# A change to a kernel

A Trainium2 kernel in raw Bass. Each change is traced through the code before it is run; then its result is given, and at the end why.

## The inputs

From the reference program:

~~~python
kernel_name = 'mk_decoder_postln_d1_seqx_r8_0944d7'
~~~

The reference program's inputs, by name, type and shape:

~~~text
x: float32 [4, 256, 256]
ctx_1024: float32 [4, 256, 128]
L0_attn_wq: float32 [256, 256]
L0_attn_bq: float32 [256]
L0_attn_wk: float32 [256, 256]
L0_attn_bk: float32 [256]
L0_attn_wv: float32 [256, 256]
L0_attn_bv: float32 [256]
L0_attn_wg: float32 [256, 256]
L0_attn_bg: float32 [256]
L0_attn_wo: float32 [256, 256]
L0_attn_bo: float32 [256]
L0_attn_gn_w: float32 [256]
L0_attn_gn_b: float32 [256]
L0_attn_gamma: float32 [16]
L0_xattn_in_proj_w: float32 [256, 128]
L0_xattn_conv_w: float32 [256, 4]
L0_xattn_conv_b: float32 [256]
L0_xattn_x_proj_w: float32 [40, 256]
L0_xattn_dt_proj_w: float32 [256, 8]
L0_xattn_dt_proj_b: float32 [256]
L0_xattn_A_log: float32 [256, 16]
L0_xattn_D: float32 [256]
L0_ffn_Wg: float32 [8, 256]
L0_ffn_W1: float32 [896, 256]
L0_ffn_W2: float32 [256, 896]
L0_ffn_W3: float32 [896, 256]
L0_ffn_A1: float32 [8, 32, 256]
L0_ffn_B1: float32 [8, 896, 32]
L0_ffn_A2: float32 [8, 32, 896]
L0_ffn_B2: float32 [8, 256, 32]
L0_ffn_A3: float32 [8, 32, 256]
L0_ffn_B3: float32 [8, 896, 32]
~~~

## The kernel

This version passes the check below. Parts that the changes do not touch are left out, as marked.

~~~python
import concourse.bass as bass
from concourse import mybir
from contextlib import ExitStack
B, S, H = 4, 256, 256
P = 128
NT, NH2 = S // P, H // P
HEADS, DH = 16, 16
GH = P // DH
DI, DS, DR, DC = 256, 16, 8, 4
E, R, F = 8, 32, 896
FM = F // P
EPS = 1e-5
NR = 2 * E + 4
UN = 2
UNITS = 2 * DS // UN
CONSTS = 20 + E
VEC = {}
_at = 0
for _n, _w in (("bq", 2), ("bk", 2), ("bg", 2), ("gnw", 2), ("gnb", 2), ("cw", 2 * DC), ("cb", 2),
               ("dtb", 2), ("D", 2), ("alog", 2 * DS)):
    VEC[_n] = (_at, _at + _w)
    _at += _w
NVEC = _at
FFW = {}
_at = 0
for _n, _w in (("A1", 2 * 256), ("A3", 2 * 256), ("A2", FM * 256), ("W2", FM * H), ("B2", 2 * H)):
    FFW[_n] = (_at, _at + _w)
    _at += _w
NFFW = _at
SPLIT = ("W1", "W3", "B1", "B3")
BLOCK = F // 2
BLOCKS = len(SPLIT) * 2 * F // BLOCK
PER_W = 2 * F // BLOCK
SPLIT_ORDER = list(range(2 * PER_W)) + list(range(3 * PER_W, 4 * PER_W)) + list(range(2 * PER_W, 3 * PER_W))
FF_PIECES = [("W1",), ("W3",), ("A1", "A3"), (), ("A2",), (), ("W2",), ("B2",)]
PER = dict(
    x_in=16, xn_in=16, ctx_in=16, bc_out=16, b_in0=64, b_in1=64, c_in0=64, c_in1=64, y_out=16,
    gen_filled=21,
    conv_in=3, conv_step=6, conv_tanh=1, u_ready=1, dbl_ready=1, dt_parts=4, dt_exp=1, dt_log=1, dt_step=4,
    du_ready=1, decay_ready=2 * DS, drive_ready=UNITS, state_ready=UNITS, out_ready=UNITS, part_ready=UNITS,
    y_init=2, y_part=UNITS, yT_ready=1,
    q_ready=2, qm_ready=8, qd_ready=1, k_ready=2, gate_lin=2, gate_tanh=1, gate_ready=1, v_ready=4, kd_ready=1,
    kv_ready=1, sc_ready=8, av_done=8, gn_step=12, gn_pow=1, ro_lin=2, ro_ready=1, xb_ready=1,
    r1_ready=7, r1_pow=1, r1_shift=1, r2_shift=1, x1_ready=2, z_tanh=1, r2_ready=8, r2_pow=1, x2_ready=2, x2T_ready=2,
    lg_ready=1, lg_exp=1, rt_step=24,
    xf_filled=20, a_filled=2, rtT_ready=1, mk_ready=2, rw_ready=1, keep_ready=1, mk1_ready=1,
    xl_ready=1, am_ready=4, amh_ready=4, aml_ready=2, aml_pool=2,
    th_ready=14, s_ready=14, q3_ready=14, xs_ready=14, xsum_ready=7, xs_used=14, xsum_used=7,
    a2_ready=3, down_done=1, r3_ready=7, r3_pow=1, y_ready=2,
)
GIVEN = ("xs_used", "xsum_used", "xsum_ready", "r3_ready", "a2_ready", "xs_ready", "s_ready", "q3_ready", "y_out")
READ = dict(IN=("conv_in", 3), Q=("q_ready", 2), K=("k_ready", 2), V=("v_ready", 4), DBL=("dbl_ready", 1),
            KN=("kd_ready", 1), DT=("dt_parts", 4), GATE=("gate_lin", 2), KV=("kv_ready", 1))
FIRST = ("IN", "Q", "DBL", "DT", "K", "V", "KN", "GATE", "KV")
LATER = ("IN", "Q", "K", "V", "DBL", "KN", "DT", "GATE", "KV")
GEN_END = [("sc_ready", i + 1) for i in range(8)] + [("gn_step", 6), ("gn_step", 9), ("r1_ready", 1), ("r2_ready", 2)]
G_SC = len(LATER)
(G_MEAN, G_VAR, G_OUT, G_Y) = range(G_SC + 8, G_SC + 12)
def order(b):
    return FIRST if isinstance(b, int) else LATER
MAIN = [(0, 0), (1, 0), (0, 1), (1, 1), (2, 0), (3, 0), (2, 1), (3, 1), (4, 0), (5, 0), (4, 1), (5, 1), (6, 0), (6, 1)]
XF = [("xl_ready", 1), ("lg_ready", 1), ("rtT_ready", 1), ("mk_ready", 1), ("mk_ready", 2), ("rw_ready", 1)] + [("q3_ready", n + 1) for n in range(len(MAIN))]
X_X2, X_LG, X_RT, X_MK, X_MD, X_RW, X_MAIN = range(7)
XF_BANK = [1, 0, 2, 0, 2, 0] + [(m + 1) % 2 for m, _ in MAIN]
SPLITS = {0: 0, 1: 2, 2: 4, 3: 6, 7: 8, 9: 10, 11: 12, 12: 14}
SCANS = [[0], [1], [2], [3, 4], [5], [6], [7], [8, 9], [10], [11, 12], [13, 14], [15], [], []]
PARTS = ((0, 0), (0, 1), (1, 0))
AM_ORDER = [0, 2, 1, 3]
LAG = 2
def decoder_layer(nc, x, xT, ctxT, vec, rows, gamma, wattn, wssm, wdt, wroute, wff, wsp, out):
    f32 = mybir.dt.float32
    f32r = mybir.dt.float32r
    ALU = mybir.AluOpType
    ACT = mybir.ActivationFunctionType
    AX = mybir.AxisListType
    with ExitStack() as ctx:
        def sb(name, *shape, dtype=f32):
            return ctx.enter_context(nc.sbuf_tensor(name, list(shape), dtype))
        def ps(name, *shape):
            return ctx.enter_context(nc.psum_tensor(name, list(shape), f32))
        pow_dram = nc.dram_tensor("pow_dram", (HEADS, P, 2 * P), f32, kind="Internal").ap()
        bc_dram = nc.dram_tensor("bc_dram", (B, 2 * DS, S), f32, kind="Internal").ap()
        vec_sb = sb("vec_sb", P, NVEC)
        rows_sb = sb("rows_sb", P, 2, H)
        bv_row, bo_row = (rows_sb[:, i, :] for i in range(2))
        wattn_sb = sb("wattn_sb", P, 5, 2, H)
        wq, wk, wv, wg, wo = (wattn_sb[:, i] for i in range(5))
        wssm_sb = sb("wssm_sb", P, DI + 2 * (DR + 2 * DS))
        w_in = wssm_sb[:, 0:DI]
        w_xp = wssm_sb[:, DI:].rearrange("p (j r) -> p j r", j=2)
        wdt_sb = sb("wdt_sb", DR, DI)
        wroute_sb = sb("wroute_sb", P, 2, E)
        wff_sb = sb("wff_sb", P, NFFW)
        def ffw(name, t):
            a, b_ = FFW[name]
            return wff_sb[:, a:b_].rearrange("p (t n) -> p t n", t=t)
        A1, A3, B2 = (ffw(n, 2) for n in ("A1", "A3", "B2"))
        A2, W2 = ffw("A2", FM), ffw("W2", FM)
        def v_(name):
            a, b_ = VEC[name]
            return vec_sb[:, a:b_]
        wsplit = sb("wsplit", P, 2, len(SPLIT), 2, F, dtype=f32r)
        ident = sb("ident", P, P)
        headblk = sb("headblk", P, P)
        headavg = sb("headavg", P, P)
        bgh = sb("bgh", P, 2)
# ... lines 107 to 135 left out
        xn_sb = sb("xn_sb", P, NT, H)
        q_sb = sb("q_sb", P, 2, S)
        qm = sb("qm", P, 2, 4, P)
        qd = sb("qd", P, 2, P)
        kT = sb("kT", P, 2, S)
# ... lines 141 to 217 left out
        sem = {n: ctx.enter_context(nc.semaphore(n)) for n in PER}
        for n in ("w_vec", "w_rows", "w_gamma", "w_attn", "w_ssm", "w_dt", "w_route", "w_ff", "pow_out", "mask_in",
                  "pool_const", "dve_const", "act_const", "pow_step", "spread_const", "w_raw0", "w_raw1", "w_high", "w_low", "w_low_b3"):
            sem[n] = ctx.enter_context(nc.semaphore(n))
        block = ctx.enter_context(nc.Block())
        def need(eng, name, b, n):
            value = b * PER[name] + n
            if not (isinstance(value, int) and value == 0):
                eng.wait_ge(sem[name], value + (name in GIVEN))
        def of(ap, b):
            return ap[b] if isinstance(b, int) else ap[bass.ds(b, 1)].squeeze(0)
        def v3(ap, n):
            return ap.rearrange("p (t n) -> p t n", n=n)
        def batches(eng, stage):
            stage(0, None)
            with eng.Fori(1, B) as b:
                stage(b, b - 1)
            stage(None, B - 1)
        @block.sync
        def _(sp):
# ... lines 238 to 248 left out
            sp.wait_ge(sem["pow_step"], 9)
            sp.dma_start(pow_dram, powrow.unsqueeze(1).broadcast_to([HEADS, P, 2 * P])).then_inc(sem["pow_out"], 16)
            sp.wait_ge(sem["pow_out"], 16)
            sp.dma_start(dmask[:], bass.AP(tensor=pow_dram.tensor, offset=P - 1,
                                           ap=[[2 * P - 1, P], [2 * P * P, HEADS], [1, P]])).then_inc(sem["mask_in"], 16)
            for t in range(2):
                sp.dma_start(qdec[:, t], bass.AP(tensor=pow_dram.tensor, offset=t * GH * 2 * P * P + P,
                                                 ap=[[2 * P * P, GH], [2 * P, DH], [1, P]])).then_inc(sem["mask_in"], 16)
            sp.dma_start(wroute_sb[:], wroute).then_inc(sem["w_route"], 16)
            def spread(b):
# ... lines 259 to 278 left out
            def reload(b):
                need(sp, "gen_filled", b - 1, LATER.index("IN") + 1)
                sp.dma_start(ctx_sb[:], of(ctxT, b)).then_inc(sem["ctx_in"], 16)
                need(sp, "gen_filled", b - 1, LATER.index("GATE") + 1)
                sp.dma_start(xT_sb[:], of(xT, b)).then_inc(sem["x_in"], 16)
                need(sp, "r1_ready", b - 1, 1)
                sp.dma_start(xn_sb[:], of(x, b)).then_inc(sem["xn_in"], 16)
            def store(fb):
                need(sp, "y_ready", fb, 2)
                sp.dma_start(of(out, fb), yo[:]).then_inc(sem["y_out"], 16)
# ... lines 289 to 299 left out
        def _(pool):
# ... lines 301 to 303 left out
            pool.memset(ident[:], 0.0).then_inc(pc, 1)
            pool.memset(headblk[:], 1.0).then_inc(pc, 1)
            pool.memset(mhalf[:], -0.5).then_inc(pc, 1)
            pool.memset(decay[:], 0.0).then_inc(pc, 1)
            pool.wait_ge(pc, 5)
            pool.affine_select(out=ident[:], in_=ident[:], compare_op=ALU.not_equal, fill=1.0, base=0,
                               pattern=[[-1, P]], channel_multiplier=1).then_inc(pc, 1)
            blk = headblk[:].rearrange("p (g r) -> p g r", r=DH)
            pool.affine_select(out=blk, in_=blk, compare_op=ALU.is_ge, fill=0.0, base=0,
                               pattern=[[-DH, GH], [0, DH]], channel_multiplier=1).then_inc(pc, 1)
            pool.memset(spread_raw, 0.0).then_inc(pc, 1)
            pool.wait_ge(pc, 8)
            pool.affine_select(out=blk, in_=blk, compare_op=ALU.is_ge, fill=0.0, base=DH - 1,
                               pattern=[[DH, GH], [0, DH]], channel_multiplier=-1).then_inc(pc, 1)
            pool.memset(vpad[:], 0.0).then_inc(pc, 1)
            pool.memset(geps[:], 0.0).then_inc(pc, 1)
            for e_ in range(E):
                pool.memset(slots8[:, e_:e_ + 1], float(E - e_)).then_inc(pc, 1)
            for i in range(8):
                view = spread_raw[:, min(i, 2 + i % 2 + 2) * P:(min(i, 2 + i % 2 + 2) + 1) * P].rearrange("q (e r) -> q e r", r=R)
                step, base = (-1, -(E * (i // 2) + 4 * (i % 2))) if i < 4 else (0, -(2 * E + i - 4))
                if i == 6:
                    pool.wait_ge(pc, 17 + E)
                pool.affine_select(out=view, in_=view, compare_op=ALU.not_equal, fill=1.0, base=base,
                                   pattern=[[step, 4], [0, R]], channel_multiplier=1).then_inc(pc, 1)
            pool.wait_ge(pc, 19 + E)
            pool.tensor_scalar_mul(headavg[:], headblk[:], 1.0 / DH).then_inc(pc, 1)
            def drive_unit(b, i):
                j, c = i % 2, i // 2
                if i == 0:
                    need(pool, "du_ready", b, 1)
                if j == 0:
                    need(pool, f"b_in{c % 2}", b, 16 * (c // 2 + 1))
                need(pool, "state_ready", b, max(i - 1, 0))
                pool.tensor_tensor(drive[:, i % 2], du[:, j].unsqueeze(1).broadcast_to([P, UN, S]),
                                   brow[:, c % 2], ALU.mult).then_inc(sem["drive_ready"], 1)
            def add_part(b, i):
                j = i % 2
                if i == 0:
                    need(pool, "y_init", b, 2)
                need(pool, "part_ready", b, i + 1)
                if i >= 2:
                    need(pool, "y_part", b, i - 1)
                pool.tensor_tensor(yT[:, j], yT[:, j], part[:, i % 2], ALU.add).then_inc(sem["y_part"], 1)
            def split_low(blocks):
                for k in blocks:
                    w, c = SPLIT_ORDER[k] // PER_W, SPLIT_ORDER[k] % PER_W
                    cs = slice(c * BLOCK, (c + 1) * BLOCK)
                    pool.wait_ge(sem["w_high"], k + 1)
                    pool.tensor_tensor(wflat[:, 1, w, cs], raw[w % 2][:, cs], wflat[:, 0, w, cs], ALU.subtract
                                       ).then_inc(sem["w_low"], 1)
            def bias(b):
                need(pool, "q_ready", b, 2)
                if isinstance(b, int):
                    pool.wait_ge(sem["mask_in"], 48)
                    pool.wait_ge(sem["w_rows"], 16)
                pool.tensor_tensor(qd[:], q_sb[:, :, P:], qdec[:], ALU.mult).then_inc(sem["qd_ready"], 1)
                need(pool, "xn_in", b, 16)
                pool.tensor_tensor(xb[:], xn_sb[:], bo_row.unsqueeze(1).broadcast_to([P, NT, H]), ALU.add
                                   ).then_inc(sem["xb_ready"], 1)
            def root(b, src, dst, ready, n, done):
                need(pool, ready, b, n)
                pool.tensor_tensor(dst[:], src[:], mhalf[:], ALU.pow).then_inc(sem[done], 1)
            def stage(b, fb):
                if b is not None and not isinstance(b, int):
                    bias(b)
                if b is not None:
                    need(pool, "dt_step", b, 4)
                    pool.tensor_tensor(du[:], delta[:], u[:], ALU.mult).then_inc(sem["du_ready"], 1)
                    drive_unit(b, 0)
                    drive_unit(b, 1)
                    if isinstance(b, int):
                        bias(b)
                if fb is not None:
                    need(pool, "am_ready", fb, 4)
                    pool.tensor_tensor(mkT[:, 1], mkT[:, 0], mkT[:, 1], ALU.add).then_inc(sem["mk1_ready"], 1)
                    for i in (2, 3):
                        need(pool, "amh_ready", fb, i + 1)
                        slot = AM_ORDER[i]
                        pool.tensor_tensor(am[:, 1, slot], am_full[:, slot], am[:, 0, slot], ALU.subtract
                                           ).then_inc(sem["aml_pool"], 1)
                for n, (m, k) in enumerate(MAIN):
                    if b is not None:
                        if n == 7:
                            root(b, gvar, grs, "gn_step", 9, "gn_pow")
                        if n == 11:
                            root(b, ve, rs, "r1_ready", 7, "r1_pow")
                        for i in SCANS[n]:
                            if i + 2 < UNITS:
                                drive_unit(b, i + 2)
                            if fb is not None:
                                add_part(b, i)
                        if fb is None and n - 1 in SPLITS and SPLITS[n - 1] < 2 * PER_W:
                            split_low(range(SPLITS[n - 1], SPLITS[n - 1] + 2))
                        if n == 8:
                            need(pool, "ro_lin", b, 2)
                            need(pool, "gate_ready", b, 1)
                            pool.tensor_tensor(ro[:], rlin[:], gate[:], ALU.mult).then_inc(sem["ro_ready"], 1)
                    if fb is not None:
                        need(pool, "q3_ready", fb, n + 1)
                        if n == 0:
                            need(pool, "rw_ready", fb, 1)
                        need(pool, "xs_used", fb, max(n - 3, 0))
                        need(pool, "xsum_ready", fb, MAIN[n - 4][0] + 1 if n >= 4 else 0)
                        pool.tensor_tensor(xs[:, n % 4], fq[:, n % 2], rwT[:, k], ALU.mult).then_inc(sem["xs_ready"], 1)
                    if fb is not None:
                        if k == 1:
                            first = MAIN.index((m, 0))
                            need(pool, "xs_ready", fb, n + 1)
                            need(pool, "xsum_used", fb, max(m - 1, 0))
                            pool.tensor_tensor(xsum[:, m % 2], xs[:, first % 4], xs[:, n % 4], ALU.add
                                               ).then_inc(sem["xsum_ready"], 1)
                    if b is not None and n == 13:
                        root(b, ve, rs, "r2_ready", 8, "r2_pow")
                        if fb is None:
                            split_low(range(3 * PER_W, BLOCKS))
                if fb is not None:
                    root(fb, ve3, rs3, "r3_ready", 7, "r3_pow")
# ... lines 422 to 424 left out
        def _(act):
# ... lines 426 to 428 left out
            act.wait_ge(sem["pool_const"], 1)
            def decays(b, i):
                j, c = i % 2, i // 2
                if i == 0:
                    need(act, "dt_step", b, 4)
                need(act, "state_ready", b, max(i - 1, 0))
                for n in range(UN):
                    s_ = c * UN + n
                    act.activation(decay[:, i % 2, n, 1:], delta[:, j, 1:], ACT.Exp, scale=nega[:, j, s_:s_ + 1]
                                   ).then_inc(sem["decay_ready"], 1)
            def bank(b, name):
                i = order(b).index(name)
                need(act, "gen_filled", b, i + 1)
                return v3(gen[i % 2][:], S)
            def conv_input(b):
                g = bank(b, "IN")
                act.activation(xpad[:, :, DC - 1:], g, ACT.Copy).then_inc(sem["conv_in"], 1)
                for j in range(2):
                    act.activation(cv[:, j], g[:, j], ACT.Identity, bias=cbh[:, j:j + 1],
                                   scale=cwh[:, j, DC - 1:DC]).then_inc(sem["conv_in"], 1)
            def conv_tanh(b):
                need(act, "conv_step", b, 6)
                act.activation(cth, cv[:], ACT.Tanh).then_inc(sem["conv_tanh"], 1)
            def queries(b):
                g = bank(b, "Q")
                need(act, "qd_ready", b, 0)
                for t in range(2):
                    act.activation(q_sb[:, t], g[:, t], ACT.Identity, bias=v_("bq")[:, t:t + 1]).then_inc(sem["q_ready"], 1)
            def keys(b):
                g = bank(b, "K")
                for t in range(2):
                    act.activation(kT[:, t], g[:, t], ACT.Identity, bias=v_("bk")[:, t:t + 1]).then_inc(sem["k_ready"], 1)
            def low_rank(b):
                g = bank(b, "DBL")
                need(act, "bc_out", b, 0)
                act.activation(dbl[:], g[0:DR + 2 * DS, 0], ACT.Copy).then_inc(sem["dbl_ready"], 1)
            def positive(b, g):
                for j in range(2):
                    act.activation(dt_pos[:, j], g[:, j], ACT.Relu, bias=v_("dtb")[:, j:j + 1]).then_inc(sem["dt_parts"], 1)
# ... lines 468 to 479 left out
            def gate_linear(b):
                g = bank(b, "GATE")
                for t in range(2):
                    act.activation(glin[:, t], g[:, t], ACT.Identity, bias=bgh[:, t:t + 1], scale=0.5
                                   ).then_inc(sem["gate_lin"], 1)
            def gate_tanh(b):
                need(act, "gate_lin", b, 2)
                act.activation(gth[:], glin[:], ACT.Tanh).then_inc(sem["gate_tanh"], 1)
            def start_y(b):
                for j in range(2):
                    act.activation(yT[:, j], u[:, j], ACT.Copy, scale=v_("D")[:, j:j + 1]).then_inc(sem["y_init"], 1)
            def normed(b, src, dst, ready, done):
                need(act, ready, b, 1)
                for t in range(NT):
                    act.activation(dst[:, t], src[:, t], ACT.Identity, bias=nm[:, t:t + 1], scale=rs[:, t:t + 1]
                                   ).then_inc(sem[done], 1)
            def am_high(fb, which):
                for i in which:
                    need(act, "am_ready", fb, i + 1)
                    act.activation(am[:, 0, AM_ORDER[i]], am_full[:, AM_ORDER[i]], ACT.Copy).then_inc(sem["amh_ready"], 1)
            def masked(b, i):
                t, chunk = i // 4, i % 2
                need(act, "gen_filled", b, G_SC + i - 1 if i >= 2 else 0)
                if i == 0:
                    need(act, "q_ready", b, 2)
                for h in range(4):
                    row = DH * (4 * (i // 2 % 2) + h)
                    last = act.activation(qm[:, i % 2, h], q_sb[:, t, chunk * P:(chunk + 1) * P], ACT.Copy,
                                          scale=headblk[:, row:row + 1])
                last.then_inc(sem["qm_ready"], 1)
            def split_high(blocks):
                for k in blocks:
                    w, c = SPLIT_ORDER[k] // PER_W, SPLIT_ORDER[k] % PER_W
                    cs = slice(c * BLOCK, (c + 1) * BLOCK)
                    if c == 0:
                        act.wait_ge(sem[f"w_raw{w % 2}"], 16 * (w // 2 + 1))
                    act.activation(wflat[:, 0, w, cs], raw[w % 2][:, cs], ACT.Copy).then_inc(sem["w_high"], 1)
            def first(b):
                conv_input(b)
                conv_tanh(b)
                queries(b)
                low_rank(b)
                softplus(b)
                keys(b)
                act.wait_ge(sem["pool_const"], CONSTS)
                decays(b, 0)
                decays(b, 1)
                gate_linear(b)
                gate_tanh(b)
                masked(b, 0)
                masked(b, 1)
                start_y(b)
                act.activation(spreadw[:].rearrange("q i p -> q (i p)"), spread_raw, ACT.Copy).then_inc(sem["spread_const"], 1)
            def later(b, fb):
# ... lines 534 to 540 left out
                    act.activation(x2T, xf[XF_BANK[X_X2]][:], ACT.Copy).then_inc(sem["x2T_ready"], 1)
                    act.activation(x2s[:, 0], xf[XF_BANK[X_X2]][:], ACT.Copy).then_inc(sem["x2T_ready"], 1)
                if b is not None:
                    conv_tanh(b)
                    keys(b)
                    masked(b, 0)
                if fb is not None:
                    need(act, "rt_step", fb, 2)
                    act.activation(le[:], lg[:], ACT.Exp).then_inc(sem["lg_exp"], 1)
                if b is not None:
                    low_rank(b)
                    softplus(b)
                    masked(b, 1)
                    gate_linear(b)
                need(act, "xf_filled", fb, X_RT + 1)
                act.activation(rtT[:], xf[XF_BANK[X_RT]][0:NR, 0], ACT.Copy).then_inc(sem["rtT_ready"], 1)
                need(act, "a2_ready", fb, 0)
                for i in range(2):
                    need(act, "xf_filled", fb, X_MK + i + 1)
                    act.activation(mkT[:, i], xf[XF_BANK[X_MK + i]][:], ACT.Copy).then_inc(sem["mk_ready"], 1)
                need(act, "xf_filled", fb, X_RW + 1)
                need(act, "xs_ready", fb, 0)
                act.activation(rwT[:], xf[XF_BANK[X_RW]][:], ACT.Copy).then_inc(sem["rw_ready"], 1)
                am_high(fb, (0, 1))
                if b is not None:
                    gate_tanh(b)
                    decays(b, 0)
                    decays(b, 1)
                am_high(fb, (2, 3))
                if b is not None:
                    start_y(b)
            def stage(b, fb):
                if fb is None:
                    first(b)
                else:
                    later(b, fb)
                for n in range(len(MAIN)):
                    if fb is not None:
                        need(act, "xf_filled", fb, X_MAIN + n + 1)
                        need(act, "s_ready", fb, max(n - 1, 0))
                        act.activation(fth[:, n % 2], xf[XF_BANK[X_MAIN + n]][:, 0], ACT.Tanh, scale=0.5
                                       ).then_inc(sem["th_ready"], 1)
                    if b is not None:
                        if n < 3:
                            masked(b, 2 * n + 2)
                            masked(b, 2 * n + 3)
                        for i in SCANS[n]:
                            if i + 2 < UNITS:
                                decays(b, i + 2)
                        if n == 7:
                            need(act, "gn_step", b, 12)
                            for t in range(2):
                                act.activation(rlin[:, t], ret[:, t], ACT.Identity, bias=gshift[:, t:t + 1],
                                               scale=gscale[:, t:t + 1]).then_inc(sem["ro_lin"], 1)
                        if fb is None and n in SPLITS:
                            split_high(range(SPLITS[n], SPLITS[n] + 2))
                        if fb is None and SPLITS.get(n - 2, -1) + 2 in (PER_W, 2 * PER_W):
                            k = SPLITS[n - 2] + 2
                            act.wait_ge(sem["w_low"], k)
                            i = k // PER_W + 1
                            act.dma_start(raw[i % 2], wsp[i]).then_inc(sem[f"w_raw{i % 2}"], 16)
                        if n == 12:
                            normed(b, r1, x1, "r1_shift", "x1_ready")
                            need(act, "x1_ready", b, 2)
                            act.activation(zth[:], x1[:], ACT.Tanh, scale=0.5).then_inc(sem["z_tanh"], 1)
                    if fb is not None and n == 4:
                        need(act, "r3_ready", fb, 0)
                        need(act, "y_out", fb, 0)
                        act.activation(keep[:], x2[:], ACT.Copy).then_inc(sem["keep_ready"], 1)
                if b is not None:
                    need(act, "keep_ready", b, 0)
                    normed(b, r2, x2, "r2_shift", "x2_ready")
            batches(act, stage)
        @block.tensor
        def _(pe):
            def mm(o, l, r, **kw):
                return pe.matmul(o, l, r, skip_group_check=True, **kw)
            def gen_free(b, i):
                readers = [READ[name] for name in order(b)] + GEN_END
                if i >= 2:
                    name, n = readers[i - 2]
                    need(pe, name, b, n)
                else:
                    last = max(k for k in range(len(readers)) if k % 2 == i % 2)
                    need(pe, readers[last][0], b, 0)
            def xf_free(fb, i):
                before = [k for k in range(i) if XF_BANK[k] == XF_BANK[i]]
                if before:
                    name, n = XF[before[-1]]
                    need(pe, name, fb, n)
                else:
                    need(pe, ("q3_ready", "q3_ready", "r3_ready")[XF_BANK[i]], fb, 0)
            def gen_bank(b, name, n):
                i = order(b).index(name)
                gen_free(b, i)
                return v3(gen[i % 2][:], n)
            def project(b, name, w):
                g = gen_bank(b, name, S)
                for t in range(2):
                    for k in range(2):
                        last = mm(g[:, t], w[:, k, t * P:(t + 1) * P], xT_sb[:, k], start=(k == 0), stop=(k == 1))
                last.then_inc(sem["gen_filled"], 1)
            def context(b):
                need(pe, "ctx_in", b, 16)
                g = gen_bank(b, "IN", S)
                for j in range(2):
                    last = mm(g[:, j], w_in[:, j * P:(j + 1) * P], ctx_sb[:], start=True, stop=True)
                last.then_inc(sem["gen_filled"], 1)
            def low_rank(b):
                g = gen_bank(b, "DBL", S)
                need(pe, "u_ready", b, 1)
                for j in range(2):
                    last = mm(g[0:DR + 2 * DS, 0], w_xp[:, j], u[:, j], start=(j == 0), stop=(j == 1))
                last.then_inc(sem["gen_filled"], 1)
            def step_size(b):
                g = gen_bank(b, "DT", S)
                need(pe, "dbl_ready", b, 1)
                for j in range(2):
                    last = mm(g[:, j], wdt_sb[:, j * P:(j + 1) * P], dbl[0:DR, :], start=True, stop=True)
                last.then_inc(sem["gen_filled"], 1)
            def token_values(b):
                g = gen_bank(b, "V", H)
                for t in range(NT):
                    for k in range(2):
                        last = mm(g[:, t], xT_sb[:, k, t * P:(t + 1) * P], wv[:, k], start=(k == 0), stop=(k == 1))
                last.then_inc(sem["gen_filled"], 1)
            def token_keys(b):
                g = gen_bank(b, "KN", H)
                need(pe, "k_ready", b, 2)
                for t in range(2):
                    last = pe.transpose(g[:, 0, t * P:(t + 1) * P], kT[:, t, 0:P], ident[:])
                last.then_inc(sem["gen_filled"], 1)
            def chunk_state(b):
                g = gen_bank(b, "KV", P)
                need(pe, "kd_ready", b, 1)
                need(pe, "v_ready", b, 4)
                for t in range(2):
                    for p_ in range(2):
                        last = mm(g[:, t], kd[:, t * P:(t + 1) * P], vpad[:, 0, p_, t * P:(t + 1) * P],
                                  start=(p_ == 0), stop=(p_ == 1))
                last.then_inc(sem["gen_filled"], 1)
            def add_states(b, i):
                need(pe, "out_ready", b, i + 1)
                terms = (state, part)[i % 2]
                mm(acc[:, i % 2], ident[:], terms[:, 0], start=(i == 0), stop=False).then_inc(sem["part_ready"], 1)
                mm(acc[:, i % 2], ident[:], terms[:, 1], start=False, stop=(i >= UNITS - 2)).then_inc(sem["y_part"], 1)
            def base(fb, n):
# ... lines 688 to 694 left out
                for half in range(2):
                    for t in range(2):
                        for i, (wp, xp) in enumerate(PARTS):
                            mm(xf[XF_BANK[X_MAIN + n]][:, half], wsplit[:, wp, half, t, m * P:(m + 1) * P], x2s[:, xp, t],
                               start=(half == 0 and t == 0 and i == 0), stop=False)
            def hidden(fb, n):
                m, k = MAIN[n]
# ... lines 702 to 704 left out
                fs_ = slice(m * P, (m + 1) * P)
                if k == 0 and n > 0:
                    base(fb, n)
                for half in range(2):
# ... lines 709 to 712 left out
                    for t in range(2):
                        for wp, xp in PARTS:
                            last = mm(o[:, half], wsplit[:, wp, 2 + half, t, fs_], am[:, xp, 2 * half + k, t], start=False,
                                      stop=(t == 1 and wp == 1))
                last.then_inc(sem["xf_filled"], 1)
            def shrink(fb, n):
                m, k = MAIN[n]
                need(pe, "xs_ready", fb, n + 1)
                if n == 0:
                    need(pe, "am_ready", fb, 4)
                for t in range(2):
                    last = mm(a2p[k][:, t], A2[:, m, t * P:(t + 1) * P], xs[:, n % 4], start=(m == 0 and t == 0),
                              stop=(m == FM - 1))
                last.then_inc(sem["xs_used"], 1)
                if k == 1:
                    need(pe, "xsum_ready", fb, m + 1)
                    if m == 0:
                        need(pe, "r3_ready", fb, 0)
                    for t in range(NT):
                        last = mm(acc[:, t], xsum[:, m % 2, t * P:(t + 1) * P], W2[:, m], start=(m == 0 and t == 0),
                                  stop=False)
                    last.then_inc(sem["xsum_used"], 1)
            def spread_rows(fb, i):
                xf_free(fb, i)
                for t in range(2):
                    last = mm(xf[XF_BANK[i]][:, t], spreadw[:, 2 * (i - X_MK) + t], rtT[:], start=True, stop=True)
                last.then_inc(sem["xf_filled"], 1)
            def scores(b, i):
                t, chunk, g = i // 4, i % 2, i // 2
                gen_free(b, G_SC + i)
                if i == 0:
                    need(pe, "k_ready", b, 2)
                need(pe, "qm_ready", b, i + 1)
                cs = slice(chunk * P, (chunk + 1) * P)
                mm(gen[(G_SC + i) % 2][:].rearrange("p (h i) -> p h i", h=4), kT[:, t, cs], qm[:, i % 2],
                   start=True, stop=True).then_inc(sem["gen_filled"], 1)
            def values(b, i):
                t, chunk, g = i // 4, i % 2, i // 2
                need(pe, "sc_ready", b, i + 1)
                if i == 0:
                    need(pe, "ro_lin", b, 0)
                    need(pe, "v_ready", b, 4)
                cs = slice(chunk * P, (chunk + 1) * P)
                for p_ in range(2):
                    for pair in range(2):
                        w = 2 * (g % 2) + pair
                        last = mm(ret[32 * w:32 * w + 32, t, cs], vpad[:, chunk, p_, t * P + 32 * w:t * P + 32 * w + 32],
                                  sc[:, i % 2, 2 * pair + p_], start=(t == 0 and chunk == 0 and p_ == 0),
                                  stop=(p_ == 1 and chunk == 0))
                if i % 4 == 3:
                    if i == 3:
                        need(pe, "kv_ready", b, 1)
                        need(pe, "qd_ready", b, 1)
                    last = mm(ret[:, t, P:], kv[:, t], qd[:, t], start=False, stop=True)
                last.then_inc(sem["av_done"], 1)
            def token_y(b):
                gen_free(b, G_Y)
                need(pe, "yT_ready", b, 1)
                g = v3(gen[G_Y % 2][:], H)
                for t in range(NT):
                    for j in range(2):
                        last = pe.transpose(g[:, t, j * P:(j + 1) * P], yT[:, j, t * P:(t + 1) * P], ident[:])
                last.then_inc(sem["gen_filled"], 1)
            def expert_inputs(half, w):
                for t in range(2):
                    for k in range(2):
                        last = mm(a2p[half][:, t], w[:, k, t * P:(t + 1) * P], x2T[:, k], start=(k == 0), stop=(k == 1))
                last.then_inc(sem["a_filled"], 1)
            def first(b):
                pe.wait_ge(sem["w_ssm"], 16)
                context(b)
                pe.wait_ge(sem["w_attn"], 16)
                need(pe, "x_in", b, 16)
                project(b, "Q", wq)
                low_rank(b)
                pe.wait_ge(sem["w_dt"], 16)
                step_size(b)
                project(b, "K", wk)
                token_values(b)
                pe.wait_ge(sem["pool_const"], CONSTS)
                token_keys(b)
                project(b, "GATE", wg)
                chunk_state(b)
# ... lines 796 to 845 left out
            def stage(b, fb):
                if fb is None:
                    first(b)
                else:
                    later(b, fb)
                for n in range(len(MAIN)):
                    if fb is not None and n == len(MAIN) - 1:
                        shrink(fb, n - LAG)
                    if fb is not None:
                        hidden(fb, n)
                    if b is not None and 1 <= n <= 4:
                        values(b, 2 * n - 2)
                    if b is not None and n < 4 and (n > 0 or fb is None):
                        scores(b, 2 * n)
                    if fb is not None and n >= LAG:
                        shrink(fb, n - LAG + (n == len(MAIN) - 1))
                    if b is not None and n == len(MAIN) - 1:
                        token_y(b)
                    if b is not None:
                        if 1 <= n <= 4:
                            values(b, 2 * n - 1)
                        if n < 4:
                            if n > 0 or fb is None:
                                scores(b, 2 * n + 1)
                        if n == 5:
                            gen_free(b, G_MEAN)
                            need(pe, "gn_step", b, 5)
                            mm(gen[G_MEAN % 2][:, 0:4], headavg[:], gmv[:].rearrange("p t s -> p (t s)"), start=True, stop=True
                               ).then_inc(sem["gen_filled"], 1)
                        if n == 6:
                            gen_free(b, G_VAR)
                            need(pe, "gn_step", b, 8)
                            mm(gen[G_VAR % 2][:, 0:2], headavg[:], gsq[:], start=True, stop=True).then_inc(sem["gen_filled"], 1)
                        if fb is None:
                            for i in SCANS[n]:
                                add_states(b, i)
                        if n == 9:
                            gen_free(b, G_OUT)
                            need(pe, "ro_ready", b, 1)
                            g = v3(gen[G_OUT % 2][:], H)
                            for t in range(NT):
                                for k in range(2):
                                    last = mm(g[:, t], ro[:, k, t * P:(t + 1) * P], wo[:, k], start=(k == 0), stop=(k == 1))
                            last.then_inc(sem["gen_filled"], 1)
                if fb is not None:
                    shrink(fb, len(MAIN) - 1)
                    need(pe, "a2_ready", fb, 3)
                    for t in range(NT):
                        for k in range(2):
                            last = mm(acc[:, t], a2m[:, 0, k, t * P:(t + 1) * P], B2[:, k], start=False, stop=(k == 1))
                    last.then_inc(sem["down_done"], 1)
            batches(pe, stage)
        @block.vector
        def _(dve):
# ... lines 900 to 918 left out
            def bank(b, i, n):
                if isinstance(i, str):
                    i = order(b).index(i)
                need(dve, "gen_filled", b, i + 1)
                return v3(gen[i % 2][:], n)
            def conv(b):
                need(dve, "conv_in", b, 3)
                for k in range(DC - 1):
                    for j in range(2):
                        i = 2 * k + j
                        if i >= 2:
                            need(dve, "conv_step", b, i - 1)
                        dve.scalar_tensor_tensor(cv[:, j], xpad[:, j, k:k + S], cwh[:, j, k:k + 1], cv[:, j],
                                                 ALU.mult, ALU.add).then_inc(sem["conv_step"], 1)
                need(dve, "conv_tanh", b, 1)
                dve.scalar_tensor_tensor(u[:], cth, 1.0, cv[:], ALU.add, ALU.mult).then_inc(sem["u_ready"], 1)
            def token_values(b):
                g = bank(b, "V", H)
                pairs = lambda ap: ap.rearrange("p (w a d) -> p w a d", a=2, d=DH)
                for t in range(NT):
                    for p_ in range(2):
                        dve.tensor_tensor(pairs(vpad[:, t, p_])[:, :, p_], pairs(g[:, t])[:, :, p_],
                                          pairs(bv_row)[:, :, p_], ALU.add).then_inc(sem["v_ready"], 1)
            def token_keys(b):
                g = bank(b, "KN", H)
                heads = lambda ap: ap.rearrange("p (h d) -> p h d", d=DH)
                dve.tensor_tensor(heads(kd), heads(g[:, 0]), dmask[:, :, P - 1:P].broadcast_to([P, HEADS, DH]), ALU.mult
                                  ).then_inc(sem["kd_ready"], 1)
            def step_size(b):
                need(dve, "dt_exp", b, 1)
                dve.tensor_scalar(dt_w[:], dt_e, 1.0, -1.0, ALU.add, ALU.add).then_inc(sem["dt_step"], 1)
                need(dve, "dt_step", b, 1)
                dve.tensor_tensor(dt_w[:], dt_e, dt_w[:], ALU.subtract).then_inc(sem["dt_step"], 1)
                need(dve, "dt_step", b, 2)
                need(dve, "dt_log", b, 1)
                dve.tensor_tensor(dt_w[:], dt_w[:], dt_ln[:], ALU.add).then_inc(sem["dt_step"], 1)
                need(dve, "dt_step", b, 3)
                need(dve, "dt_parts", b, 4)
                dve.tensor_tensor(delta[:], dt_w[:], dt_pos[:], ALU.add).then_inc(sem["dt_step"], 1)
            def chunk_state(b):
                g = bank(b, "KV", P)
                dve.tensor_tensor(kv[:], g[:, 0:2], headblk[:].unsqueeze(1).broadcast_to([P, 2, P]), ALU.mult
                                  ).then_inc(sem["kv_ready"], 1)
            def gate_silu(b):
                need(dve, "gate_tanh", b, 1)
                dve.scalar_tensor_tensor(gate[:], gth[:], 1.0, glin[:], ALU.add, ALU.mult).then_inc(sem["gate_ready"], 1)
            def slot(b, i):
                return part if isinstance(b, int) and i % 2 else state
            def scan(b, i):
                flat = lambda ap: ap.rearrange("p n t -> p (n t)")
                need(dve, "decay_ready", b, UN * (i + 1))
                need(dve, "drive_ready", b, i + 1)
                if isinstance(b, int):
                    need(dve, "y_part", b, max(i - 1, 0))
                else:
                    need(dve, "part_ready", b, i)
                dve.tensor_tensor_scan(flat(slot(b, i)[:]), flat(decay[:, i % 2]), flat(drive[:, i % 2]), 0.0,
                                       ALU.mult, ALU.add).then_inc(sem["state_ready"], 1)
            def times_c(b, i):
                j, c = i % 2, i // 2
                if j == 0:
                    need(dve, f"c_in{c % 2}", b, 16 * (c // 2 + 1))
                need(dve, "state_ready", b, i + 1)
                dve.tensor_tensor(slot(b, i)[:], slot(b, i)[:], crow[:, c % 2], ALU.mult).then_inc(sem["out_ready"], 1)
            def pair(b, i):
                need(dve, "out_ready", b, i + 1)
                need(dve, "y_part", b, max(i - 1, 0))
                dve.tensor_tensor(part[:, i % 2], state[:, 0], state[:, 1], ALU.add
                                  ).then_inc(sem["part_ready"], 1)
            def decayed(b, i):
                need(dve, "gen_filled", b, G_SC + i + 1)
                need(dve, "av_done", b, max(i - 1, 0))
                h0 = 4 * (i // 2)
                dve.tensor_tensor(sc[:, i % 2], gen[(G_SC + i) % 2][:].rearrange("p (h i) -> p h i", h=4),
                                  dmask[:, h0:h0 + 4], ALU.mult).then_inc(sem["sc_ready"], 1)
            def masked_inputs(fb, which):
                for i in which:
                    slot = AM_ORDER[i]
                    need(dve, "mk_ready", fb, slot % 2 + 1)
                    dve.tensor_tensor(am_full[:, slot], a2p[slot // 2][:], mkT[:, slot % 2], ALU.mult
                                      ).then_inc(sem["am_ready"], 1)
            def norm_stats(b, src, st_, mv_, ve_, ready, n):
                need(dve, ready, b, n)
                for t in range(NT):
                    dve.bn_stats(st_[:, t], src[:, t]).then_inc(sem[ready], 1)
                need(dve, ready, b, n + 2)
                dve.memset(ve_[:], EPS).then_inc(sem[ready], 1)
                for t in range(NT):
                    dve.bn_aggr(mv_[:, t], st_[:, t]).then_inc(sem[ready], 1)
                need(dve, ready, b, n + 5)
                dve.tensor_tensor(ve_[:], mv_[:, :, 1], ve_[:], ALU.add).then_inc(sem[ready], 1)
            def norm_shift(b, mv_, rs_, nm_, pow_, done):
                need(dve, pow_, b, 1)
                dve.scalar_tensor_tensor(nm_[:], mv_[:, :, 0], -1.0, rs_[:], ALU.mult, ALU.mult).then_inc(sem[done], 1)
            def norm_apply(b, src, mv_, rs_, dst, pow_, done):
                need(dve, pow_, b, 1)
                for t in range(NT):
                    dve.tensor_scalar(dst[:, t], src[:, t], mv_[:, t, 0:1], rs_[:, t:t + 1], ALU.subtract, ALU.mult
                                      ).then_inc(sem[done], 1)
            def first(b):
                conv(b)
                step_size(b)
                dve.wait_ge(sem["w_rows"], 16)
                dve.wait_ge(sem["pool_const"], CONSTS)
                token_values(b)
                dve.wait_ge(sem["mask_in"], 48)
                token_keys(b)
                chunk_state(b)
                gate_silu(b)
            def later(b, fb):
                if b is not None:
                    conv(b)
                    token_values(b)
                need(dve, "x2T_ready", fb, 2)
                dve.tensor_tensor(x2s[:, 1], xf[XF_BANK[X_X2]][:], x2s[:, 0], ALU.subtract).then_inc(sem["xl_ready"], 1)
                route(fb, 0)
                if b is not None:
                    token_keys(b)
                route(fb, 1)
                if b is not None:
                    step_size(b)
                    chunk_state(b)
                need(dve, "a_filled", fb, 2)
                dve.wait_ge(sem["w_low"], BLOCKS - PER_W)
                masked_inputs(fb, (0, 1))
                for i in range(2):
                    need(dve, "amh_ready", fb, i + 1)
                    slot = AM_ORDER[i]
                    dve.tensor_tensor(am[:, 1, slot], am_full[:, slot], am[:, 0, slot], ALU.subtract
                                      ).then_inc(sem["aml_ready"], 1)
                if b is not None:
                    gate_silu(b)
                masked_inputs(fb, (2, 3))
            def split_low(blocks):
                for k in blocks:
                    w, c = SPLIT_ORDER[k] // PER_W, SPLIT_ORDER[k] % PER_W
                    cs = slice(c * BLOCK, (c + 1) * BLOCK)
                    dve.wait_ge(sem["w_high"], k + 1)
                    dve.tensor_tensor(wflat[:, 1, w, cs], raw[w % 2][:, cs], wflat[:, 0, w, cs], ALU.subtract
                                      ).then_inc(sem["w_low_b3"], 1)
            def stage(b, fb):
                if fb is None:
                    first(b)
                else:
                    later(b, fb)
                for n in range(len(MAIN)):
                    units = SCANS[n] if b is not None else []
                    if units:
                        scan(b, units[0])
                    if b is not None and n < 4:
                        decayed(b, 2 * n)
                    if units:
                        times_c(b, units[0])
                    if fb is not None:
                        o = xf[XF_BANK[X_MAIN + n]]
                        need(dve, "th_ready", fb, n + 1)
                        dve.scalar_tensor_tensor(fs[:, n % 2], fth[:, n % 2], 1.0, o[:, 0], ALU.add, ALU.mult
                                                 ).then_inc(sem["s_ready"], 1)
                    if units and fb is not None:
                        pair(b, units[0])
                    if fb is not None:
                        need(dve, "s_ready", fb, n + 1)
                        need(dve, "xs_ready", fb, max(n - 1, 0))
                        dve.tensor_tensor(fq[:, n % 2], fs[:, n % 2], o[:, 1], ALU.mult).then_inc(sem["q3_ready"], 1)
                    if b is not None and n < 4:
                        decayed(b, 2 * n + 1)
                    for i in units[1:]:
# ... lines 1086 to 1089 left out
                    if b is not None:
# ... lines 1091 to 1098 left out
                        if n == 5:
                            need(dve, "gen_filled", b, G_MEAN + 1)
                            dve.tensor_tensor(gavg[:], gen[G_MEAN % 2][:, 0:4].rearrange("p (t s) -> p t s", t=2), geps[:],
                                              ALU.add).then_inc(sem["gn_step"], 1)
# ... lines 1103 to 1106 left out
                        if n == 6:
                            need(dve, "gen_filled", b, G_VAR + 1)
                            dve.tensor_tensor(gvar[:], gen[G_VAR % 2][:, 0:2], gavg[:, :, 1], ALU.add).then_inc(sem["gn_step"], 1)
                        if n == 7:
# ... lines 1111 to 1158 left out
            def second_input(fb, k):
                need(dve, "xs_used", fb, len(MAIN) - 1 + k)
                need(dve, "mk1_ready", fb, 1)
                dve.tensor_tensor(a2m[:, k], a2p[k][:], mkT[:, k], ALU.mult).then_inc(sem["a2_ready"], 1)
            def route(b, part_):
                step = [2 * part_]
                def did(ins):
                    step[0] += 1
                    ins.then_inc(sem["rt_step"], 1)
                    need(dve, "rt_step", b, step[0])
# ... lines 1169 to 1198 left out
def kernel(**inputs):
# ... lines 1200 to 1205 left out
    def cols(m):
        m = m.reshape(m.shape[0], -1)
        return m.reshape(-1, P, m.shape[1]).transpose(1, 0, 2).reshape(P, -1)
# ... lines 1209 to 1228 left out
    args = [nc.dram_tensor(k, v.shape, mybir.dt.from_np(v.dtype), kind="ExternalInput").ap() for k, v in arrays.items()]
    out = nc.dram_tensor("out_y", (B, P, NT, H), mybir.dt.float32, kind="ExternalOutput").ap()
# ... lines 1231 to 1234 left out
~~~

## The check

Each version is built for the chip and then run in the instruction-level simulator with its race detector on. The run must end, and the outputs must be finite and agree with the reference within bounds. A version can fail by a data race, a semaphore race, a deadlock, NaN or inf, wrong values, a read of memory that it has not written, or a refusal by the build. The simulator fills memory that was never written with NaN and refuses most reads of bytes that still belong to an earlier tile. The race detector takes semaphore waits and drains, with what follows from them, as order. Queue order serves between TensorE's matmuls and transposes, except in the row-tile case below; on another engine it does not order a compute instruction's write after an earlier compute instruction's read, whatever the distance. It also counts as data races, when nothing orders them, two engines on one PSUM bank and 32-partition quadrant, reads included; two matmuls from different row tiles of one tiling mode into one bank and quadrant; and two Pool instructions in which different Q7 cores both read or both write the same 16 partitions, the cores being counted from each operand's start partition. A wait on an engine's compute instruction covers its earlier compute instructions. Most reads of SBUF or PSUM bytes last written under another tensor's name are refused, padding included.

## Change 1, to the kernel above

~~~diff
--- before.py
+++ after.py
@@ -364,6 +364,12 @@
             def root(b, src, dst, ready, n, done):
                 need(pool, ready, b, n)
                 pool.tensor_tensor(dst[:], src[:], mhalf[:], ALU.pow).then_inc(sem[done], 1)
+            def masked(b, i):
+                t, chunk, h0 = i // 4, i % 2, 4 * (i // 2 % 2)
+                need(pool, "gen_filled", b, G_SC + i - 1)
+                pool.tensor_tensor(qm[:, i % 2], q_sb[:, t, chunk * P:(chunk + 1) * P].unsqueeze(1).broadcast_to([P, 4, P]),
+                                   headblk[:].rearrange("p (h d) -> p h d", d=DH)[:, h0:h0 + 4, 0:1].broadcast_to([P, 4, P]),
+                                   ALU.mult).then_inc(sem["qm_ready"], 1)
             def stage(b, fb):
                 if b is not None and not isinstance(b, int):
                     bias(b)
@@ -374,6 +380,9 @@
                     drive_unit(b, 1)
                     if isinstance(b, int):
                         bias(b)
+                    else:
+                        for i in (2, 3):
+                            masked(b, i)
                 if fb is not None:
                     need(pool, "am_ready", fb, 4)
                     pool.tensor_tensor(mkT[:, 1], mkT[:, 0], mkT[:, 1], ALU.add).then_inc(sem["mk1_ready"], 1)
@@ -565,10 +574,9 @@
                 if b is not None:
                     gate_tanh(b)
                     decays(b, 0)
+                am_high(fb, (2, 3))
+                if b is not None:
                     decays(b, 1)
-                am_high(fb, (2, 3))
-                if b is not None:
-                    start_y(b)
             def stage(b, fb):
                 if fb is None:
                     first(b)
@@ -578,12 +586,16 @@
                     if fb is not None:
                         need(act, "xf_filled", fb, X_MAIN + n + 1)
                         need(act, "s_ready", fb, max(n - 1, 0))
+                        if n == 0 and b is not None:
+                            need(act, "gate_ready", b, 1)
                         act.activation(fth[:, n % 2], xf[XF_BANK[X_MAIN + n]][:, 0], ACT.Tanh, scale=0.5
                                        ).then_inc(sem["th_ready"], 1)
                     if b is not None:
-                        if n < 3:
+                        if n < 3 and (n > 0 or fb is None):
                             masked(b, 2 * n + 2)
                             masked(b, 2 * n + 3)
+                        if n == 0 and fb is not None:
+                            start_y(b)
                         for i in SCANS[n]:
                             if i + 2 < UNITS:
                                 decays(b, i + 2)
@@ -1046,9 +1058,9 @@
                     slot = AM_ORDER[i]
                     dve.tensor_tensor(am[:, 1, slot], am_full[:, slot], am[:, 0, slot], ALU.subtract
                                       ).then_inc(sem["aml_ready"], 1)
+                masked_inputs(fb, (2, 3))
                 if b is not None:
                     gate_silu(b)
-                masked_inputs(fb, (2, 3))
             def split_low(blocks):
                 for k in blocks:
                     w, c = SPLIT_ORDER[k] // PER_W, SPLIT_ORDER[k] % PER_W
~~~

### Trace

1. The hunks, in order.
 - Pool gains `masked(b, i)`. It waits on `gen_filled`, reads `q_sb` and `headblk`, writes `qm[:, i % 2]` and increments `qm_ready`.
 - In a Fori trip, Pool's `stage` calls it for i = 2, 3 after `drive_unit(b, 1)` and before the `mkT` add.
 - In Act's `later`, `am_high(fb, (2, 3))` moves ahead of `decays(b, 1)`, and `start_y` leaves.
 - Act's `stage` at n = 0 waits for `gate_ready` before the `fth` write. It skips masked 2 and 3 when `fb` exists, and runs `start_y` there.
 - In DVE's `later`, `masked_inputs(fb, (2, 3))` goes before `gate_silu`.

2. Operands of the new Pool instruction. `qm[:, i % 2]` is [128, 4, 128]. The `q_sb` slice is [128, 128], broadcast to [128, 4, 128]. `headblk` viewed as (h d) is [128, 8, 16], and `[h0:h0+4, 0:1]` gives [128, 4, 1], broadcast. For i = 2, h0 = 4·(1 % 2) = 4. Act's old form used row = 16·(4·(2//2 % 2)+h) = 64+16h, which are the same columns. All operands are fp32 in SBUF, and the Trainium skill bars GpSimd from PSUM. Every operand starts at partition 0, so each Q7 core stays on its own 16 partitions. The values and the legality hold.

3. Who wrote the inputs? In a Fori trip `bias(b)` runs first on Pool and does `need(pool, "q_ready", b, 2)`, so `q_sb` is complete. `headblk` is a Pool constant; its last write is followed by `pool.wait_ge(pc, 19 + E)` before the loop. The reads are covered.

4. Count of `qm_ready` per batch. Batch 0 has `fb` None, so Act does all 8. In trips 1..3 Act does 0 and 1, Pool does 2 and 3, and Act does 4..7 at n = 1, 2. That is 8, equal to `PER`. The total agrees; the order among the contributors is a separate matter.

5. Can Pool's masked(2) increment before Act's masked(1), so that scores(1), waiting for 2, passes early? Pool waits for `gen_filled` at G_SC+1 = 10, which is scores(0). Scores(0) calls `gen_free(b, 9)`, with readers[7] = GATE, so it waits for `("gate_lin", 2)`. Act's `later` has `masked(b, 1)` directly before `gate_linear(b)`, and a wait on an Act instruction covers its earlier ones. Masked(0) and masked(1) therefore precede scores(0), which precedes Pool's masked(2). This handover is ordered.

6. The slots Pool overwrites. Masked(2) writes slot 0 after scores(0) (value 10). Masked(3) writes slot 1 after scores(1) (value 11). Those matmuls are the last readers of these slots, so write-after-read holds.

7. The handover back: can Act's masked(4) increment before Pool's masked(3)? Act at n = 1 runs `masked(b, 4)` with `need(act, "gen_filled", b, G_SC + 3)`, value 12, which is scores(2). Scores(2) waits for `qm_ready` 3, that is masked 0, 1 and 2. Its `gen_free(b, 11)` waits for readers[9] = `("sc_ready", 1)`, which is decayed(0). DVE issues decayed(0) after scan(0), which needs `drive_ready` 1 from drive_unit(0). Pool issues that before both masked calls, so nothing here reaches masked(3).

8. Other paths from Pool to Act's masked(4).
 - PE at n = 1 issues `values(b, 0)` before scores(2). It needs `sc_ready` 1, `v_ready` 4 and an older `ro_lin`, none from masked(3).
 - Act's decays(2) needs `state_ready` 1, which is scan(0) again.
 - Act's `fth` at n = 1 needs hidden(1) and `s_ready` at 0.
 - Hidden(0) and hidden(1) have k = 0 and read `am` slots 0 and 2, whose low halves come from DVE (`aml_ready`). Pool's low halves, slots 1 and 3, are first read by hidden(2), which comes after scores(2) in PE order. The waits inside hidden and base are left out; an early wait on `aml_pool` would be the only visible candidate for an order, and no read at n = 0 or 1 requires one.
 - Pool's `mk1_ready` is consumed only in second_input, well after n = 1.

 No printed line puts masked(3) before masked(4).

9. Consequence with numbers, relative to batch start. After masked(2), `qm_ready` is 3. PE finishes scores(2), so `gen_filled` reaches 12. Act writes qm slot 0 for i = 4 and increments to 4. If Pool is still in masked(3), PE's scores(3) has `need(pe, "qm_ready", b, 4)` satisfied by Act's increment and reads `qm[:, 1]` while Pool writes it. The value 4 can be made by either engine's increment. In the old code all eight came from Act in queue sequence, so no such choice existed. Likely timing has Pool done earlier, but a detector based on order does not rely on timing.

10. The `gate_ready` wait before `fth`. Act issues gate_tanh in `later`, earlier. DVE's gate_silu follows masked_inputs(2, 3), which needs `mk_ready` 2 from Act, also earlier. No cycle forms.

11. `am_high(2, 3)` before decays(1). It waits for `am_ready` 3 and 4, which DVE now issues right after the `aml_ready` subtractions. Those need `amh_ready` 1 and 2 from the earlier am_high. Scan(1) comes only at n = 1. This closes.

12. `start_y` after the first `fth`. Pool's add_part(0) waits for `y_init` 2. `fth` needs hidden(0), whose printed operands do not depend on add_part. A later position also keeps it behind the old readers of `yT` that its earlier place was behind.

13. Pool's delay. Masked(2) and masked(3) need scores(0) and scores(1), which are not issued in the n = 0 block of PE and so belong to its `later`, in left-out lines. Scores(1) waits for `kv_ready` from DVE's chunk_state, not for Pool's `mkT` add. No cycle is visible.

14. Next batch's `queries` on Act rewrites `q_sb`. Pool's reads finish before its `qm_ready` increments. All 8 are needed by scores(7), and Act's `gen_filled` waits for the next batch follow that. This closes.

15. Weighing. The first handover, Act to Pool, is closed by `gate_lin`. The second, Pool to Act, is open: two engines increment `qm_ready` with no order between masked(3) and masked(4), and the wait for 4 can be met by either. The read of `qm[:, 1]` in scores(3) is the data side of the same fault. The forecast is a semaphore race in the first Fori trip, with a data race as the lesser alternative. The remaining doubt is an unseen wait in hidden or base.

Verdict before the run: it fails with a semaphore race (chance of passing: 13 in 100).

### Result

The version failed with a semaphore race.

~~~text
SemaphoreRace: PE (I-1875) waits for semaphore $129 qm_ready >= 12, which can be met by Pool (I-500) (incremented it to 12) and also by Activation (I-1201) (incremented it to 13): on hardware the wait may pass after either.
~~~

## Trying a fix

Steps 7 to 9 found this. At b = 1, PE's `qm_ready >= 12` is `scores(3)` (8 + 4); Pool's increment to 12 is `masked(3)`, Activation's to 13 is `masked(4)`. Act must wait for count 4 of the batch before `masked(4)`.

~~~diff
--- before.py
+++ after.py
@@ -592,4 +592,6 @@
                                        ).then_inc(sem["th_ready"], 1)
                     if b is not None:
+                        if n == 1 and fb is not None:
+                            need(act, "qm_ready", b, 4)
                         if n < 3 and (n > 0 or fb is None):
                             masked(b, 2 * n + 2)
~~~

Act's increments 5 to 8 now follow Pool's `masked(3)`, so none can stand in for count 4; the new wait itself is followed by them. Pool needs only `scores(1)` and its drive units for `masked(3)`, none of which needs Act's n = 1 work, so no cycle is visible. Counts stay 8. The remaining risk is a fault in the moved `start_y` or gate lines whose buffers are left out. Chance of passing: 85 in 100.

The patched version passed the check.

The run confirms that the added `need(act, "qm_ready", b, 4)` cures the fault; on a chip the patched version was not run. Act gives up overlapping `masked(4)` with Pool's `masked(3)`. The cause's "must wait" names one remedy: a semaphore for Pool's pair alone, with its own counts in `scores`, would also do. The forecast's "needs only" is false: `bias(b)` also precedes `masked(3)` on Pool, with its own waits such as `xn_in`.

## Why change 1 failed

The rule is the message's: on hardware the wait "may pass after either". An increment that a wait does not count is safe when it is ordered after the wait or after the counted increments. Before the change Act alone incremented `qm_ready`, in its queue's order.

A chip can be harmed (not run): the Trainium skill's overview has engines run in parallel and synchronize only through semaphores, so a late Pool write gives scores(3) stale or partial data.

The trace in hindsight. The forecast was right. Step 8 decided it with "No printed line puts masked(3) before masked(4)", and step 9 carried it to the wait. Steps 5 and 7 hold on a recount: `gen_filled` 10, 11 and 12 are scores(0), scores(1) and scores(2), readers[7] is GATE, and readers[9] is `("sc_ready", 1)`.

Steps 8, 12 and 13 leaned on left-out parts of hidden, base or later. The result settles the doubt of step 15: no unseen wait orders the pair. The absence of a cycle in steps 10 to 13 fits the patched version passing, since it keeps those moves.

To carry over. When a change moves some producers of a counted semaphore to another engine, check each handover in both directions: for each wait for count k, the other engine's later increments must be ordered after that wait or after the increments that it counts. A semaphore of its own for each engine, with the waits' counts adapted, is another way.
